# A change to a kernel

A Trainium2 kernel in raw Bass. Each change is traced through the code before it is run; then its result is given, and at the end why.

## The inputs

The reference program's inputs, by name, type and shape:

~~~text
x: float32 [16, 128, 512]
ctx_2048: float32 [16, 128, 512]
L0_xattn_Wq: float32 [512, 128]
L0_xattn_Wkv: float32 [1024, 128]
L0_xattn_Wout: float32 [128, 512]
L0_xattn_bout: float32 [128]
L0_ffn_w_gate: float32 [2048, 512]
L0_ffn_w_up: float32 [2048, 512]
L0_ffn_w_down: float32 [512, 2048]
L1_xattn_Wq: float32 [128, 128]
L1_xattn_bq: float32 [128]
L1_xattn_Wk: float32 [128, 128]
L1_xattn_bk: float32 [128]
L1_xattn_Wv: float32 [128, 128]
L1_xattn_bv: float32 [128]
L1_xattn_Wo: float32 [128, 128]
L1_xattn_bo: float32 [128]
L1_ffn_gate_weight: float32 [32, 512]
L1_ffn_gate_up_proj: float32 [32, 384, 512]
L1_ffn_down_proj: float32 [32, 512, 192]
L1_ffn_similarity: float32 [32, 32]
~~~

## The kernel

This version passes the check below. Parts that the changes do not touch are left out, as marked.

~~~python
import concourse.bass as bass
from concourse import mybir
from contextlib import ExitStack
F32 = mybir.dt.float32
F16 = mybir.dt.float16
BF16 = mybir.dt.bfloat16
U32 = mybir.dt.uint32
I32 = mybir.dt.int32
ACT = mybir.ActivationFunctionType
ALU = mybir.AluOpType
AX = mybir.AxisListType
P = 128
B, S, D = 16, 128, 512
KD = D // P
H = 8
DH0 = 64
DH1 = 16
# ... lines 18 to 27 left out
WS = 64.0
HS = 2.0 ** -10
def block_products(nc, out, pairs, start, stop):
    for n, (a, b) in enumerate(pairs):
        last = nc.tensor.matmul(out, a, b, start=start and n == 0, stop=stop and n == len(pairs) - 1)
    return last
# ... lines 34 to 40 left out
        block = ctx.enter_context(nc.Block())
# ... lines 42 to 58 left out
        def _(act):
            act.wait_ge(step, B + 1)
            act.activation(root[:, :], veps[:, :], ACT.Sqrt).then_inc(rooted, 1)
# ... lines 62 to 66 left out
        block = ctx.enter_context(nc.Block())
        @block.sync
        def _(sp):
            for src, raw, _, _ in items:
                sp.dma_start(raw, src).then_inc(loaded, 16)
            sp.wait_ge(loaded, 16 * len(items))
        @block.gpsimd
        def _(pool):
            pool.wait_ge(loaded, 16 * len(items))
            for _, raw, _, _ in items:
                pool.tensor_scalar(raw, raw, WS, None, ALU.mult).then_inc(scaled, 1)
        @block.scalar
        def _(act):
            for n, (_, raw, hi, _) in enumerate(items):
                act.wait_ge(scaled, n + 1)
                act.activation(hi, raw, ACT.Copy).then_inc(high, 1)
        @block.vector
        def _(dve):
            for n, (_, raw, hi, lo) in enumerate(items):
                dve.wait_ge(high, n + 1)
                dve.tensor_tensor(lo, raw, hi, ALU.subtract)
def prepare_attention(nc, tag, items, consts, ctx_load, pool_sets, vector_sets, stats, mv, rstd, x_in=None):
    with ExitStack() as ctx:
        sem = lambda n: ctx.enter_context(nc.semaphore(tag + n))
# ... lines 91 to 94 left out
        block = ctx.enter_context(nc.Block())
# ... lines 96 to 108 left out
        def _(pool):
            for place, value, _ in pool_sets[:2]:
                pool.memset(place, value).then_inc(zeroed, 1)
            pool.wait_ge(loaded, 16 * len(items))
            for _, raw, _, _ in items:
                pool.tensor_scalar(raw, raw, WS, None, ALU.mult).then_inc(scaled, 1)
            for place, value, _ in pool_sets[2:]:
                pool.memset(place, value).then_inc(zeroed, 1)
# ... lines 117 to 167 left out
def clear(nc, semaphores):
    with nc.Block() as block:
        @block.gpsimd
        def _(pool):
            nc.clear_and_free_semaphores(semaphores)
# ... lines 173 to 176 left out
def need(eng, sem, count):
    if not isinstance(count, int) or count > 0:
        eng.wait_ge(sem, count)
# ... lines 180 to 193 left out
def attention(nc, layer, x_all, stats, mv, rstd, d):
# ... lines 195 to 203 left out
    MR = 64 if L0 else 96
# ... lines 205 to 208 left out
    semaphores = []
    with ExitStack() as ctx:
        sb = lambda n, s, t: ctx.enter_context(nc.sbuf_tensor(f"a{layer}_{n}", s, t))
        sem = lambda n: semaphores.append(nc.alloc_semaphore(name=f"a{layer}_{n}")) or semaphores[-1]
        ps = lambda n, s: ctx.enter_context(nc.psum_tensor(f"a{layer}_{n}", s, F32))
# ... lines 214 to 216 left out
            wo = sb("wo", [P, KD, P], F32)
# ... lines 218 to 224 left out
            w_h, w_l = sb("w_h", [P, 5, P], F16), sb("w_l", [P, 5, P], F16)
            wo = sb("wo", [P, PAIRS, P], F32)
            vecs = sb("vecs", [P, 5], F32)
            bout = vecs[:, 4:5]
            bv = sb("bv", [P, P], F32)
            cos, sin = sb("cos", [P, D], F32), sb("sin", [P, D], F32)
            rot_a, rot_b = sb("rot_a", [P, 2, D], F32), sb("rot_b", [P, 2, D], F32)
            q_st, k_st = sb("q_st", [P, 2, H, D], F16), sb("k_st", [P, 2, H, D], F16)
            scratch = nc.dram_tensor("a1_scratch", (2, 4, P, D), F16, kind="Internal").ap()
        qk_h, qk_l = sb("qk_h", [P, NQK if L0 else 2, D], F16), sb("qk_l", [P, NQK if L0 else 2, D], F16)
# ... lines 235 to 238 left out
        ctx_in = sb("ctx_in", [P, D], F32)
        xn = sb("xn", [P, D], F32)
        xh, xl = sb("xh", [P, D], F16), sb("xl", [P, D], F16)
        ch, cl = sb("ch", [P, D], F16), sb("cl", [P, D], F16)
        negmax = sb("negmax", [P, 2, KD], F32)
        ident32 = sb("ident32", [P, P], F32)
        mask4 = sb("mask4", [KD, KD, P], F32)
        probs = sb("probs", [P, RAWS, KD, D], F32)
        p_h, p_l = sb("p_h", [P, 2, KD, D], F16), sb("p_l", [P, 2, KD, D], F16)
        sums = sb("sums", [P, 2, D], F32)
        plain = sb("plain", [P, 2, D], F32)
        heads_out = sb("heads_out", [P, PAIRS, D], F32)
        ps_max, ps_st, ps_o = ps("ps_max", [P, 2, D]), ps("ps_st", [P, 2, D]), ps("ps_o", [P, 2, D])
        ps_misc, ps_tr = ps("ps_misc", [P, D]), ps("ps_tr", [P, D])
# ... lines 253 to 258 left out
        words = lambda a: a.rearrange("p a k h n -> p (a k h) n").bitcast(U32)
        def first_context(sp):
            sp.dma_start(ctx_in[:, :], d["ctx"][0, :, :]).then_inc(ctx_loaded, 16)
# ... lines 262 to 287 left out
        block = ctx.enter_context(nc.Block())
        FIRST = 6
        def first_bank(t):
            return (ps_misc[:, :], ps_tr[:, :], ps_st[:, 0, :], ps_st[:, 1, :], ps_o[:, 0, :], ps_o[:, 1, :])[t % FIRST]
# ... lines 292 to 314 left out
            def load_context(n):
                src = d["ctx"][n, :, :] if isinstance(n, int) else d["ctx"][bass.ds(n, 1), :, :].rearrange("a p n -> p (a n)")
                sp.dma_start(ctx_in[:, :], src).then_inc(ctx_loaded, 16)
# ... lines 318 to 356 left out
            def split_inputs(n):
                need(pool, in_high, n + 1)
                need(pool, projected, TILES * n)
                pool.tensor_tensor(xl[:, :], xn[:, :], xh[:, :], ALU.subtract)
            def split_context():
                pool.tensor_tensor(cl[:, :], ctx_in[:, :], ch[:, :], ALU.subtract).then_inc(inputs_split, 1)
            def normalise(n, p):
                need(pool, recip, PAIRS * n + p + 1)
                if p == 0:
                    need(pool, out_proj, n)
                pool.tensor_tensor(heads_out[:, p, :], plain[:, p % 2, :], sums[:, p % 2, :], ALU.mult).then_inc(pair_done, 1)
# ... lines 368 to 370 left out
            def rotate(n, m):
                need(pool, rot_step, 4 * n + 2 * m + 2)
                pool.tensor_tensor(rot_a[:, m, :], rot_a[:, m, :], rot_b[:, m, :], ALU.add).then_inc(rotated, 1)
            def rotated_lows(n, m):
                need(pool, evac_high, 2 * n + m + 1)
                pool.tensor_tensor(qk_l[:, m, :], rot_a[:, m, :], qk_h[:, m, :], ALU.subtract).then_inc(lows, 1)
# ... lines 377 to 466 left out
            def transpose_maxima(batch, h):
                g = H * batch[0] + h
                need(pe, maxed, 4 * g + 4)
                need(pe, maxrow, g)
                nc.tensor.transpose(ps_tr[0:KD, 0:P], negmax[:, h % 2, :], ident32[:, :]).then_inc(tposed, 1)
# ... lines 472 to 503 left out
            def project_out(m):
                need(pe, pair_done, PAIRS * (m + 1))
                block_products(nc, ps_misc[:, :], [(wo[:, k, :], heads_out[:, k, :]) for k in range(PAIRS)], True, True).then_inc(out_proj, 1)
# ... lines 507 to 554 left out
            def rotated_high(n, m):
                need(act, rotated, 2 * n + m + 1)
                if m == 0:
                    need(act, stacked, 16 * STACKS * n)
                act.activation(qk_h[:, m, :], rot_a[:, m, :], ACT.Copy).then_inc(evac_high, 1)
# ... lines 560 to 566 left out
            def input_highs(n):
                need(act, normed, n + 1)
                need(act, ctx_loaded, 16 * n + 16)
                need(act, projected, TILES * n)
                act.activation(xh[:, :], xn[:, :], ACT.Copy)
                act.activation(ch[:, :], ctx_in[:, :], ACT.Copy).then_inc(in_high, 1)
            def exponential(batch, h, j):
                g = H * batch[0] + h
                need(act, p_split, KD * (g - RAWS) + j + 1)
                need(act, scores, 4 * g + j + 1)
                act.activation(probs[:, h % RAWS, j, :], ps_st[:, j % 2, :], ACT.Exp, scale=1.0 if L0 else DH1 ** -0.5).then_inc(exped, 1)
# ... lines 578 to 582 left out
            def take_out(n, h):
                if not L0 and h % 2 != 1:
                    return
                u = h if L0 else h // 2
                half = slice(64 * (u % 2), 64 * (u % 2) + 64)
                slot = (u // 2) % 2
                need(act, weighted, KD * (H * n + h) + KD)
                need(act, pair_done, PAIRS * n + u // 2 - 1)
                act.activation(sums[half, slot, :], ps_o[64:128, u % 2, :], ACT.Copy)
                act.activation(plain[half, slot, :], ps_o[0:64, u % 2, :], ACT.Copy).then_inc(o_out, 1)
# ... lines 593 to 629 left out
        def _(dve):
            def norm(n):
                need(dve, inputs_split, n)
                dve.tensor_scalar(xn[:, :], dynamic(x_all, n), dynamic(mv, n)[:, 0:1], dynamic(rstd, n),
                                  ALU.subtract, ALU.mult).then_inc(normed, 1)
            def maxima(batch, h, t):
                g = H * batch[0] + h
                need(dve, max_scores, 4 * g + t + 1)
                if t == 0:
                    need(dve, tposed, g - 1)
                dve.tensor_reduce(negmax[:, h % 2, t:t + 1], ps_max[:, t % 2, :], AX.X, ALU.max, negate=True).then_inc(maxed, 1)
            def maxima_rows(batch, h):
                n, par = batch
                need(dve, tposed, H * n + h + 1)
                dst = (q_hm if L0 else q_st)[MR:MR + KD, par, h, :].rearrange("p (a n) -> p a n", a=KD)
                dve.tensor_tensor(dst, ps_tr[0:KD, 0:P].unsqueeze(1).to_broadcast([KD, KD, P]), mask4[:, :, :], ALU.mult).then_inc(maxrow, 1)
            def tile_work(n, par, t, bank=ps_misc[:, :]):
# ... lines 647 to 656 left out
                if t < 4:
                    m = t // 2
                    need(dve, lows, 2 * n + m - 1)
                    table, dst = (sin, rot_b) if t % 2 else (cos, rot_a)
# ... lines 661 to 665 left out
            def invert(m, p, quarter):
                if quarter == 0:
                    need(dve, o_out, UNITS * m + 2 * p + 2)
                part = sums[:, p % 2, D // 4 * quarter:D // 4 * quarter + D // 4]
                ins = dve.reciprocal(part, part)
                if quarter == 3:
                    ins.then_inc(recip, 1)
            def add_residual(m):
                need(dve, out_proj, m + 1)
                xb = dynamic(x_all, m)
                dve.scalar_tensor_tensor(xb, ps_misc[:, :], bout if not L0 else bout[:, :], xb, ALU.add, ALU.add).then_inc(residual, 1)
                need(dve, residual, m + 1)
                dve.bn_stats(dynamic(stats, m), xb)
# ... lines 679 to 704 left out
            if not L0:
                dve.tensor_scalar(vecs[:, 0:4], vecs[:, 0:4], WS, None, ALU.mult).then_inc(bias_set, 1)
                dve.tensor_scalar(bv[:, :], bv[:, :], WS, None, ALU.mult).then_inc(bias_set, 1)
                dve.wait_ge(bias_set, 2)
# ... lines 709 to 721 left out
    clear(nc, semaphores)
def quantise_weights(nc, wq, means, d):
    N = KD * FF
    with ExitStack() as ctx:
        sb = lambda n, s, t: ctx.enter_context(nc.sbuf_tensor("qw_" + n, s, t))
        sem = lambda n: ctx.enter_context(nc.semaphore("qw_" + n))
# ... lines 728 to 733 left out
        loaded, step, one_set, summed = [sem(f"loaded{n}") for n in range(3)], sem("step"), sem("one_set"), sem("summed")
        block = ctx.enter_context(nc.Block())
        @block.sync
        def _(sp):
            for n, name in enumerate(("wgT", "wuT", "wdT")):
                sp.dma_start(raw[:, n, :].rearrange("p (k n) -> p k n", k=N // d[name].shape[1]),
                             d[name].rearrange("(k p) n -> p k n", p=P)).then_inc(loaded[n], 16)
            for n in range(3):
                sp.wait_ge(loaded[n], 16)
        @block.gpsimd
        def _(pool):
            pool.memset(ones[:, :], 1.0).then_inc(one_set, 1)
        @block.tensor
        def _(pe):
            pe.wait_ge(one_set, 1)
            for n in range(3):
                pe.wait_ge(step, 9 * n + 2)
                nc.tensor.matmul(total[:, n:n + 1], ones[:, :], psum_in[:, n:n + 1], start=True, stop=True).then_inc(summed, 1)
        @block.vector
        def _(dve):
            for n in range(3):
                at = [9 * n]
                def link(ins):
                    at[0] += 1
                    ins.then_inc(step, 1)
                    dve.wait_ge(step, at[0])
                dve.wait_ge(loaded[n], 16)
                w = raw[:, n, :]
                link(dve.tensor_reduce(part[:, n, :], w.rearrange("p (a b) -> p a b", a=P), AX.X, ALU.add, apply_absolute_value=True))
                link(dve.tensor_reduce(psum_in[:, n:n + 1], part[:, n, :], AX.X, ALU.add))
                dve.wait_ge(summed, n + 1)
                link(dve.tensor_scalar(means[:, n:n + 1], total[:, n:n + 1], 1.0 / (D * FF), Q_EPS, ALU.mult, ALU.max))
                link(dve.reciprocal(inv[:, n:n + 1], means[:, n:n + 1]))
                link(dve.tensor_scalar(w, w, inv[:, n:n + 1], 1.0, ALU.mult, ALU.min))
                link(dve.tensor_scalar(w, w, -1.0, MAGIC, ALU.max, ALU.add))
# ... lines 769 to 774 stand in the diff
    CH = (B // G) * NC_
    LAG = 19
    PREPARED_AT = (2, 6, 10, 14)
    HALF = FF // 2
    VECTOR_BLOCKS = (0, 2, 3)
    with ExitStack() as ctx:
        sb = lambda n, s, t: ctx.enter_context(nc.sbuf_tensor("f_" + n, s, t))
        sem = lambda n: ctx.enter_context(nc.semaphore("f_" + n))
        wq = sb("wq", [P, 3, KD * FF], BF16)
        means = sb("means", [P, 3], F32)
        quantise_weights(nc, wq, means, d)
        wg = wq[:, 0, :].rearrange("p (k n) -> p k n", k=KD)
        wu = wq[:, 1, :].rearrange("p (k n) -> p k n", k=KD)
        wd = wq[:, 2, :].rearrange("p (k n) -> p k n", k=NC_)
        had = sb("had", [P, NA, NA * P], F16)
        ones = sb("ones", [P, P], F32)
        ident32 = sb("ident32", [P, P], F32)
        xn = sb("xn", [P, 2, D], F32)
# ... lines 793 to 800 left out
        hh, hl = sb("hh", [P, 2, NC_, G * P], F16), sb("hl", [P, 2, NC_, G * P], F16)
# ... lines 802 to 809 left out
        ps_gu = ctx.enter_context(nc.psum_tensor("f_gu", [P, 2, G * P], F32))
        ps_qT = ctx.enter_context(nc.psum_tensor("f_ps_qT", [P, NC_ // 2, P], BF16))
        ps_misc = ctx.enter_context(nc.psum_tensor("f_misc", [P, D], F32))
        (const_in, const_set, had_set, shifted, normed, amax_step, amax_ready, x_rounded, xq_ready, diag_ready, x_tposed, xT_kept, spread, gs_ready,
         g_done, u_done, gate_scaled, silued, h_ready, paired, butterflied, high_done, low_done, f_done, peaked, peak_step, scale_ready, rounded,
         q_ready, q_tposed, qT_kept, y_done, y_added, nothing_set, lower_cleared) = (sem(n) for n in (
# ... lines 816 to 818 left out
        block = ctx.enter_context(nc.Block())
# ... lines 820 to 828 left out
        def next_tile(n):
            g, at = n // NC_ + 1, n % NC_
# ... lines 831 to 844 left out
        def _(sp):
            sp.dma_start(hb[:, :, :].rearrange("p a n -> p (a n)"), d["had"]).then_inc(const_in, 16)
            sp.dma_start(ident32[:, :], d["ident"]).then_inc(const_in, 16)
            sp.wait_ge(nothing_set, 1)
            for n in range(B):
                lower = y_tok[SEL * P * (B + n):SEL * P * (B + n + 1), :]
                sp.dma_start(lower.rearrange("(p k) (c n) -> p (k c) n", k=SEL, n=P), nothing[:, :].unsqueeze(1).to_broadcast([P, SEL * KD, P])).then_inc(lower_cleared, 16)
            sp.wait_ge(const_in, 32)
            sp.wait_ge(lower_cleared, 16 * B)
# ... lines 854 to 884 left out
        def _(pe):
            def transpose_tokens(k, downs):
# ... lines 887 to 891 left out
                for c in range(KD):
                    last = nc.tensor.transpose(xT[:, c, :], xq[:, k % 2, tokens(c)], ident[:, :])
                last.then_inc(x_tposed, 1)
            def spread_scales(g, downs):
# ... lines 896 to 898 left out
                for t in range(G):
                    last = nc.tensor.matmul(ps_misc[:, tokens(t)], ones[:, :], adiag[:, t, :], start=True, stop=True)
# ... lines 901 to 921 left out
            def transpose_quantised(i, half):
                pe.wait_ge(q_ready, 2 * i + half + 1)
                need(pe, qT_kept, 2 * i + half)
                for c in range(NC_ // 2):
                    at = HALF * half + P * c
                    last = nc.tensor.transpose(ps_qT[:, c, :], q[:, at:at + P], ident[:, :])
                last.then_inc(q_tposed, 1)
            def down(i, half, tiles, spreads):
# ... lines 930 to 934 left out
                last = block_products(nc, ps_misc[:, :], [(qT[:, NA * bb + a, :], wd[:, NB * a + bb, :]) for bb in (2 * half, 2 * half + 1) for a in range(NA)],
# ... lines 936 to 969 left out
            def normalise(k):
                act.wait_ge(shifted, 1)
                need(act, xq_ready, k - 1)
                act.activation(xn[:, k % 2, :], x_all[:, k, :], ACT.Identity, bias=shift[:, k:k + 1], scale=rstd[:, k, :]).then_inc(normed, 1)
# ... lines 974 to 1133 left out
def mixture_of_experts(nc, x_all, mv, rstd, ident, d, y_tok, out):
    T = B
    with ExitStack() as ctx:
        sb = lambda n, s, t: ctx.enter_context(nc.sbuf_tensor("m_" + n, s, t))
# ... lines 1138 to 1142 left out
        rows = nc.dram_tensor("m_rows", (T * P, 2 * D), F16, kind="Internal").ap()
        table = nc.dram_tensor("m_table", (E * CAP, 2), U32, kind="Internal").ap()
# ... lines 1145 to 1153 left out
    n, q, half = e
# ... lines 1155 to 1164 left out
        n, q, half = tile
        need(pool, scattered[q], 16 * SEL * half)
        pool.sem_inc(held, 1)
        at = TOPK * n + first
        pool.tensor_copy(idx_now[:, q, :], slot[:, at:at + SEL] if isinstance(n, int) else slot[:, bass.ds(at, SEL)]).then_inc(set_, 1)
        at = 2 * TOPK * n + 2 * first
# ... lines 1171 to 1179 left out
def route(nc, xT, comb, w8, slot, flags, rows, table, x_all, mv, rstd, ident, d):
    T, K = B, TOPK
    with ExitStack() as ctx:
        sb = lambda n, s, t: ctx.enter_context(nc.sbuf_tensor("r_" + n, s, t))
        sem = lambda n: ctx.enter_context(nc.semaphore("r_" + n))
        held = sem("waits_held")
        gw_h, gw_l = sb("gw_h", [P, KD * E], F16), sb("gw_l", [P, KD * E], F16)
        with nc.sbuf_tensor("r_gw_raw", [P, KD * E], F32) as raw:
            split_weights(nc, "r_", [(d["gate_w"], raw[:, :], gw_h[:, :], gw_l[:, :])])
        ident16 = sb("ident16", [P, P], F16)
        ident32 = sb("ident32", [P, P], F32)
        before = sb("before", [P, P], F32)
# ... lines 1192 to 1200 left out
        normed, high, split, tposed, kept, logit_done, logit_kept = (sem(n) for n in (
            "normed", "high", "split", "tposed", "kept", "logit_done", "logit_kept"))
        row_stored = [sem("row_stored0"), sem("row_stored1")]
        with nc.sbuf_tensor("r_xn", [P, 2, D], F32) as xn, nc.sbuf_tensor("r_xs", [P, 2, 2 * D], F16) as xs, \
                nc.psum_tensor("r_t", [P, 2, 2 * KD, P], F16) as ps_t, nc.psum_tensor("r_l", [P, 2, D], F32) as ps_l, nc.Block() as block:
# ... lines 1206 to 1298 left out
        probs = sb("probs", [P, T, E], F32)
# ... lines 1300 to 1331 left out
            def _(act):
                act.wait_ge(exp_in, 1)
                act.activation(expd[:, :, :], probs[:, :, :], ACT.Exp).then_inc(exp_done, 1)
            @block.gpsimd
            def _(pool):
                pool.wait_ge(slots_made, 1)
                scatter_tokens(pool, slot, places, table, idx_now, tok_now, set_upper, scattered_upper, held, 0)
                pool.wait_ge(slots_made, 2)
                pool.wait_ge(flagged, 1)
                with pool.If(lower_kept(pool, flags) > 0):
                    scatter_tokens(pool, slot, places, table, idx_now, tok_now, set_lower, scattered_lower, held, SEL)
# ... lines 1343 to 1464 left out
        sb = lambda n, s, t: ctx.enter_context(nc.sbuf_tensor("s_" + n, s, t))
        sem = lambda n: ctx.enter_context(nc.semaphore("s_" + n))
# ... lines 1467 to 1482 left out
        ident32 = sb("ident32", [P, P], F32)
# ... lines 1484 to 1489 left out
        block = ctx.enter_context(nc.Block())
# ... lines 1491 to 1710 left out
def combine_tokens(nc, flags, w8, y_tok, x_all, out):
    BUFS = 4
    with ExitStack() as ctx:
        sb = lambda n, s, t: ctx.enter_context(nc.sbuf_tensor("c_" + n, s, t))
        sem = lambda n: ctx.enter_context(nc.semaphore("c_" + n))
# ... lines 1716 to 1718 left out
        block = ctx.enter_context(nc.Block())
# ... lines 1720 to 1736 left out
        def _(dve):
            with dve.If(slots_suffice(dve, flags) > 0):
                def add(n, first, loaded_, partial_, added_):
                    dve.wait_ge(loaded_[n % BUFS], 16 * (n // BUFS) + 16)
                    for k in range(SEL):
                        at = TOPK * n + first + k
# ... lines 1743 to 1753 left out
        def _(act):
            with act.If(slots_suffice(act, flags) > 0):
                for n in range(B):
                    act.wait_ge(added, n + 1)
                    act.dma_start(out[n, :, :], x_all[:, n, :]).then_inc(stored, 16)
                act.wait_ge(stored, 16 * B)
def experts_on_all(nc, flags, xT, comb, x_all, d, out):
    T, TG = B, 4
    U = 2
# ... lines 1763 to 1765 left out
    GU = KD * 2 * DFF
    with ExitStack() as ctx:
        sb = lambda n, s, t: ctx.enter_context(nc.sbuf_tensor("e_" + n, s, t))
        sem = lambda n: ctx.enter_context(nc.semaphore("e_" + n))
        waits_held = sem("waits_held")
        raw = sb("raw", [P, GU + 2 * D], F32)
        w_h, w_l = sb("w_h", [P, U, GU + 2 * D], F16), sb("w_l", [P, U, GU + 2 * D], F16)
# ... lines 1773 to 1775 left out
        ps_gu = ctx.enter_context(nc.psum_tensor("e_gu", [P, 6, D], F32))
# ... lines 1777 to 1781 left out
        block = ctx.enter_context(nc.Block())
# ... lines 1783 to 1818 left out
        def _(pe):
            with pe.If(slots_suffice(pe, flags) < 1):
                pe.sem_inc(y_done, C_Y)
                def gate_up(n, s):
# ... lines 1823 to 1826 left out
                    for m in range(3):
# ... lines 1828 to 1832 left out
                        last = block_products(nc, ps_gu[:, 3 * p + m, :], pairs, True, True)
                    last.then_inc(gu_done, 1)
                def down(n, s):
                    u, p = s // TG, s % 2
                    pe.wait_ge(h_split, n + 1 + C2)
                    for t in range(4):
# ... lines 1839 to 1843 left out
                        block_products(nc, ps_y[:, t % 2, :], pairs, True, True).then_inc(y_done, 1)
# ... lines 1845 to 1853 left out
        def _(act):
            with act.If(slots_suffice(act, flags) < 1):
                def weight_highs(e, u):
# ... lines 1857 to 1859 left out
                    act.activation(w_h[:, u, :], raw[:, :], ACT.Copy, scale=WS).then_inc(highed, 1)
                def turn(it, last):
                    for s in range(NS):
# ... lines 1863 to 1866 left out
                        act.activation(sg[LO, p, 1, :], ps_gu[0:DB, 3 * p + 1, :], ACT.Silu, scale=1 / WS).then_inc(silued, 1)
# ... lines 1868 to 1875 left out
        def _(dve):
            with dve.If(slots_suffice(dve, flags) < 1):
# ... lines 1878 to 1880 left out
                def weight_lows(e, u):
                    dve.wait_ge(highed, e + 1)
                    dve.scalar_tensor_tensor(w_l[:, u, :], raw[:, :], WS, w_h[:, u, :], ALU.mult, ALU.subtract).then_inc(w_split, 1)
                def add(n, s):
                    for t in range(4):
# ... lines 1886 to 1889 left out
                        dve.scalar_tensor_tensor(x_all[:, tile, :], ps_y[:, t % 2, :], w, x_all[:, tile, :], ALU.mult, ALU.add).then_inc(y_added, 1)
                expert = [0]
                def turn(it, last):
                    expert[0] = U * it
                    for s in range(NS):
# ... lines 1895 to 1899 left out
                        dve.scalar_tensor_tensor(h[LO, p, 1, :], ps_gu[LO, 3 * p + 1, :], 1 / WS, sg[LO, p, 1, :], ALU.mult, ALU.mult).then_inc(h_made, 1)
# ... lines 1901 to 1903 left out
                        if s > 0:
                            add(n - 1, s - 1)
                    add(NS * it + NS - 1, NS - 1)
                weight_lows(0, 0)
                with dve.Fori(0, E // U - 1) as it:
                    turn(it, False)
                turn(E // U - 1, True)
def build(nc, d, out):
    with ExitStack() as ctx:
        sb = lambda n, s, t: ctx.enter_context(nc.sbuf_tensor(n, s, t))
        x_all = sb("x_all", [P, B, D], F32)
        stats = sb("stats", [P, B, 6], F32)
        mv = sb("mv", [P, B, 2], F32)
        rstd = sb("rstd", [P, B], F32)
        ident = sb("ident", [P, P], BF16)
        y_tok = nc.dram_tensor("m_y_tok", (2 * SEL * B * P, D), F32, kind="Internal").ap()
        rstd3 = rstd[:, :].unsqueeze(2)
# ... lines 1921 to 1927 stand in the diff
    a = {k: np.asarray(v) for k, v in inp.items()}
    col = lambda v: v.reshape(-1, 1)
    half = DH1 // 2
    swap = np.arange(P).reshape(H, 2, half)[:, ::-1, :].reshape(-1)
    arr = {
        "x": a["x"], "ctx": a["ctx_2048"],
# ... lines 1934 to 1940 stand in the diff
        "sim": a["L1_ffn_similarity"],
    }
    g = a["L1_ffn_gate_up_proj"]
    order = np.concatenate([np.arange(P), np.arange(P, DFF), np.arange(DFF + P, 2 * DFF), np.arange(DFF, DFF + P)])
    arr["guT"] = g[:, order, :].transpose(0, 2, 1)
    arr["dnT"] = a["L1_ffn_down_proj"].transpose(0, 2, 1)
    inv_freq = (1.0 / np.float32(10000.0) ** (np.arange(0, DH1, 2, dtype=np.float32) / np.float32(DH1))).astype(np.float32)
    f = np.arange(D, dtype=np.float32)[:, None] * inv_freq[None, :]
    pos = np.tile(np.concatenate([f, f], axis=-1).T, (H, 1)).astype(np.float64)
    sign = np.tile(np.concatenate([-np.ones(half), np.ones(half)]), H)[:, None]
    arr["cos"] = (np.cos(pos) / WS).astype(np.float32)
    arr["sin"] = (sign * np.sin(pos) / WS).astype(np.float32)
    arr["mask4"] = (np.eye(KD)[:, :, None] * np.ones(P) / WS).astype(np.float32)
    arr["before"] = np.triu(np.ones((P, P), dtype=np.float32), 1)
    arr["ident"] = np.eye(P, dtype=np.float32)
# ... lines 1956 to 1975 left out
~~~

## The check

Each version is built for the chip and then run in the instruction-level simulator with its race detector on. The run must end, and the outputs must be finite and agree with the reference within bounds. A version can fail by a data race, a semaphore race, a deadlock, NaN or inf, wrong values, a read of memory that it has not written, or a refusal by the build. The simulator fills memory that was never written with NaN and refuses most reads of bytes that still belong to an earlier tile.

## Change 1, to the kernel above

~~~diff
--- before.py
+++ after.py
@@ -769,6 +769,388 @@
                 link(dve.tensor_scalar(wq[:, n, :], w, -MAGIC, None, ALU.add))
                 at[0] += 2
                 dve.sem_inc(step, 2)
+def rotary_attention(nc, x_all, stats, mv, rstd, d):
+    STEPS = 32
+    RING = 3
+    AHEAD = 24
+    HG = 4
+    MR = 96
+    M = 2 * DH1
+    NAMES = ["wq1T", "wq1pT", "wk1T", "wk1pT", "wv1T"]
+    GROUPS = 2 * B
+    AT_VALUES, AT_OUT = 3, 26
+    AT_TILES = {16: 0, 18: 1, 20: 2, 22: 3}
+    semaphores = []
+    with ExitStack() as ctx:
+        sb = lambda n, s, t: ctx.enter_context(nc.sbuf_tensor("a1_" + n, s, t))
+        sem = lambda n: semaphores.append(nc.alloc_semaphore(name="a1_" + n)) or semaphores[-1]
+        ps = lambda n, s: ctx.enter_context(nc.psum_tensor("a1_" + n, s, F32))
+        w_h, w_l = sb("w_h", [P, 5, P], F16), sb("w_l", [P, 5, P], F16)
+        w_raw = sb("w_raw", [P, 5, P], F32)
+        wo = sb("wo", [P, 2, P], F32)
+        vecs = sb("vecs", [P, 5], F32)
+        bv = sb("bv", [P, P], F32)
+        cos, sin = sb("cos", [P, D], F32), sb("sin", [P, D], F32)
+        ident32 = sb("ident32", [P, P], F32)
+        rot_a, rot_b = sb("rot_a", [P, 2, D], F32), sb("rot_b", [P, 2, D], F32)
+        qk_h, qk_l = sb("qk_h", [P, 2, D], F16), sb("qk_l", [P, 2, D], F16)
+        q_st, k_st = sb("q_st", [P, RING, H, D], F16), sb("k_st", [P, RING, H, D], F16)
+        values = sb("values", [P, 2, KD, H, M], F32)
+        ctx_in, xn = sb("ctx_in", [P, D], F32), sb("xn", [P, D], F32)
+        xh, xl = sb("xh", [P, D], F16), sb("xl", [P, D], F16)
+        ch, cl = sb("ch", [P, D], F16), sb("cl", [P, D], F16)
+        negmax = sb("negmax", [P, 2, KD * HG], F32)
+        max_rows = sb("max_rows", [KD * HG, 2, P], F16)
+        probs = sb("probs", [P, 3, HG, D], F32)
+        plain = sb("plain", [P, 2, D], F32)
+        compact = sb("compact", [P, 2, HG * D // P], F32)
+        inverse = sb("inverse", [P, 2, D], F32)
+        heads_out = sb("heads_out", [P, 2, D], F32)
+        halves_d = nc.dram_tensor("a1_dram_halves", (2, 4, P, D), F16, kind="Internal").ap()
+        sums_d = nc.dram_tensor("a1_dram_sums", (2, HG, D), F32, kind="Internal").ap()
+        inverse_d = nc.dram_tensor("a1_dram_inverse", (2, HG, D), F32, kind="Internal").ap()
+        ps_max, ps_st, ps_o = ps("ps_max", [P, 2, D]), ps("ps_st", [P, 2, D]), ps("ps_o", [P, 2, D])
+        ps_misc, ps_tr = ps("ps_misc", [P, D]), ps("ps_tr", [P, D])
+        (ctx_loaded, bias_set, normed, in_high, inputs_split, projected, rot_step, rotated, evac_high, lows, ring_set, ones_set,
+         max_scores, maxed, tposed, maxrow, rows_in, scores, exped, v_sum, weighted, kept, sums_out, compact_in, recip, inverse_out, inverse_in,
+         normalised, out_proj, residual) = (sem(n) for n in (
+             "ctx_loaded bias_set normed in_high inputs_split projected rot_step rotated evac_high lows ring_set ones_set "
+             "max_scores maxed tposed maxrow rows_in scores exped v_sum weighted kept sums_out compact_in recip inverse_out inverse_in "
+             "normalised out_proj residual").split())
+        spilled, stacked = ([sem(f"{n}_{t}") for t in "qk"] for n in ("spilled", "stacked"))
+        words = lambda a: a.rearrange("p a h n -> p (a h) n").bitcast(U32)
+        def first_context(sp):
+            sp.dma_start(ctx_in[:, :], d["ctx"][0, :, :]).then_inc(ctx_loaded, 16)
+        prepare_attention(
+            nc, "a1_", [(d[n], w_raw[:, k, :], w_h[:, k, :], w_l[:, k, :]) for k, n in enumerate(NAMES)],
+            [(ident32[:, :], d["ident"]), (wo[:, :, :], d["wo1T"].rearrange("(k p) n -> p k n", p=P)), (cos[:, :], d["cos"]), (sin[:, :], d["sin"]),
+             (bv[:, :], d["bv1"].to_broadcast([P, P]))]
+            + [(vecs[:, n:n + 1], d[name]) for n, name in enumerate(["bq1", "bq1p", "bk1", "bk1p", "bo1"])],
+            first_context,
+            [(words(k_st[:, 0:2, :, :]), 0, 0), (values[:, :, :, :, DH1:M].rearrange("p a k h n -> p (a k h) n"), WS, 0), (inverse[:, :, :], 0.0, 0)],
+            [(words(q_st[:, 0:2, :, :]), 0, 0), (words(k_st[MR:MR + KD, 0:2, :, :]), 0x54005400, 1)], stats, mv, rstd[:, :, 0])
+        block = ctx.enter_context(nc.Block())
+        def first_bank(i):
+            return (ps_misc[:, :], ps_tr[:, :], ps_st[:, 0, :], ps_st[:, 1, :], ps_o[:, 0, :], ps_o[:, 1, :])[i % 6]
+        @block.sync
+        def _(sp):
+            def load_context(n):
+                need(sp, inputs_split, n)
+                sp.dma_start(ctx_in[:, :], d["ctx"][n, :, :]).then_inc(ctx_loaded, 16)
+            def spill(n, m):
+                need(sp, lows, 2 * n + m + 1)
+                need(sp, stacked[m], 48 * (n - 1))
+                sp.dma_start(halves_d[n % 2, 2 * m, :, :], qk_h[:, m, :]).then_inc(spilled[m], 16)
+                sp.dma_start(halves_d[n % 2, 2 * m + 1, :, :], qk_l[:, m, :]).then_inc(spilled[m], 16)
+            def stack(n, m):
+                if n == 2 and m == 0:
+                    sp.wait_ge(ring_set, 2)
+                need(sp, scores, STEPS * (n - RING + 1))
+                need(sp, spilled[m], 32 * n + 32)
+                dst, order = ((q_st, (0, 1, 0)), (k_st, (0, 0, 1)))[m]
+                for r, half in enumerate(order):
+                    sp.dma_start(dst[DH1 * r:DH1 * r + DH1, n % RING, :, :],
+                                 halves_d[n % 2, 2 * m + half, :, :].rearrange("(h c) n -> c h n", c=DH1)).then_inc(stacked[m], 16)
+            def place_maxima(g):
+                n, heads = g // 2, slice(HG * (g % 2), HG * (g % 2) + HG)
+                sp.wait_ge(maxrow, g + 1)
+                for a in range(KD):
+                    sp.dma_start(q_st[MR + a:MR + a + 1, n % RING, heads, P * a:P * a + P],
+                                 max_rows[HG * a:HG * a + HG, g % 2, :]).then_inc(rows_in, 16)
+            def store_sums(g):
+                sp.wait_ge(kept, g + 1)
+                need(sp, compact_in, 16 * (g - 1))
+                for hh in range(HG):
+                    at = M * hh + DH1
+                    sp.dma_start(sums_d[g % 2, hh:hh + 1, :], plain[at:at + 1, g % 2, :]).then_inc(sums_out, 16)
+            def load_compact(g):
+                sp.wait_ge(sums_out, 16 * HG * (g + 1))
+                need(sp, inverse_out, 16 * (g - 1))
+                sp.dma_start(compact[:, g % 2, :], sums_d[g % 2, :, :].rearrange("h (p n) -> (h p) n", n=HG * D // P)).then_inc(compact_in, 16)
+            def store_inverse(g):
+                sp.wait_ge(recip, g + 1)
+                need(sp, inverse_in, 16 * HG * (g - 1))
+                sp.dma_start(inverse_d[g % 2, :, :].rearrange("h (p n) -> (h p) n", n=HG * D // P), compact[:, g % 2, :]).then_inc(inverse_out, 16)
+            def spread_inverse(g):
+                sp.wait_ge(inverse_out, 16 * (g + 1))
+                need(sp, normalised, g - 1)
+                for hh in range(HG):
+                    sp.dma_start(inverse[M * hh:M * hh + DH1, g % 2, :], inverse_d[g % 2, hh:hh + 1, :].to_broadcast([DH1, D])).then_inc(inverse_in, 16)
+            def halves(n):
+                for m in range(2):
+                    spill(n, m)
+                for m in range(2):
+                    stack(n, m)
+            load_context(1)
+            halves(0)
+            place_maxima(0)
+            load_context(2)
+            halves(1)
+            for n in range(B):
+                for g in (2 * n, 2 * n + 1):
+                    late = g % 2 == 1
+                    if g > 0:
+                        store_sums(g - 1)
+                        load_compact(g - 1)
+                    if g + 1 < GROUPS:
+                        place_maxima(g + 1)
+                    if late and n + 2 < B:
+                        spill(n + 2, 0)
+                    if g > 0:
+                        store_inverse(g - 1)
+                        spread_inverse(g - 1)
+                    if not late and 0 < n and n + 2 < B:
+                        load_context(n + 2)
+                    if late and n + 2 < B:
+                        stack(n + 2, 0)
+                        spill(n + 2, 1)
+                        stack(n + 2, 1)
+            store_sums(GROUPS - 1)
+            load_compact(GROUPS - 1)
+            store_inverse(GROUPS - 1)
+            spread_inverse(GROUPS - 1)
+            sp.wait_ge(ctx_loaded, 16 * B)
+            for m in range(2):
+                sp.wait_ge(stacked[m], 48 * B)
+            sp.wait_ge(rows_in, 16 * KD * GROUPS)
+            sp.wait_ge(inverse_in, 16 * HG * GROUPS)
+        @block.gpsimd
+        def _(pool):
+            def split_inputs(n):
+                need(pool, in_high, n + 1)
+                need(pool, projected, 5 * n)
+                pool.tensor_tensor(xl[:, :], xn[:, :], xh[:, :], ALU.subtract)
+                pool.tensor_tensor(cl[:, :], ctx_in[:, :], ch[:, :], ALU.subtract).then_inc(inputs_split, 1)
+            def rotate(n, m):
+                need(pool, rot_step, 4 * n + 2 * m + 2)
+                pool.tensor_tensor(rot_a[:, m, :], rot_a[:, m, :], rot_b[:, m, :], ALU.add).then_inc(rotated, 1)
+            def rotated_lows(n, m):
+                need(pool, evac_high, 2 * n + m + 1)
+                need(pool, spilled[m], 32 * n)
+                pool.tensor_tensor(qk_l[:, m, :], rot_a[:, m, :], qk_h[:, m, :], ALU.subtract).then_inc(lows, 1)
+            def normalise(g):
+                pool.wait_ge(inverse_in, 16 * HG * (g + 1))
+                need(pool, out_proj, g // 2)
+                pool.tensor_tensor(heads_out[:, g % 2, :], plain[:, g % 2, :], inverse[:, g % 2, :], ALU.mult).then_inc(normalised, 1)
+            split_inputs(0)
+            for m in range(2):
+                rotate(0, m)
+                rotated_lows(0, m)
+            split_inputs(1)
+            pool.memset(words(q_st[:, 2:3, :, :]), 0).then_inc(ring_set, 1)
+            pool.memset(words(k_st[:, 2:3, :, :]), 0).then_inc(ring_set, 1)
+            for m in range(2):
+                rotate(1, m)
+                rotated_lows(1, m)
+            for n in range(B):
+                if n + 2 < B:
+                    split_inputs(n + 2)
+                if n > 0:
+                    normalise(2 * n - 1)
+                if n + 2 < B:
+                    for m in range(2):
+                        rotate(n + 2, m)
+                        rotated_lows(n + 2, m)
+                normalise(2 * n)
+            normalise(GROUPS - 1)
+        @block.tensor
+        def _(pe):
+            def project(n, t, bank):
+                need(pe, inputs_split, n + 1)
+                if t < 4:
+                    a, al = (xh, xl) if t < 2 else (ch, cl)
+                    last = block_products(nc, bank, [(w_h[:, t, :], a[:, :]), (w_h[:, t, :], al[:, :]), (w_l[:, t, :], a[:, :])], True, True)
+                else:
+                    for m in range(KD):
+                        c = slice(P * m, P * m + P)
+                        last = block_products(nc, bank[:, c], [(ch[:, c], w_h[:, 4, :]), (ch[:, c], w_l[:, 4, :]), (cl[:, c], w_h[:, 4, :])],
+                                              True, True)
+                last.then_inc(projected, 1)
+            def max_product(i):
+                n, g, t, hh = i // STEPS, i // 16, i % 16 // HG, i % HG
+                if i % STEPS == 0:
+                    for m in range(2):
+                        pe.wait_ge(stacked[m], 48 * (n + 1))
+                need(pe, maxed, i - 1)
+                h = HG * (g % 2) + hh
+                nc.tensor.matmul(ps_max[:, i % 2, :], q_st[0:MR, n % RING, h, P * t:P * t + P], k_st[0:MR, n % RING, h, :],
+                                 start=True, stop=True).then_inc(max_scores, 1)
+            def transpose_maxima(g):
+                pe.wait_ge(maxed, 16 * g + 16)
+                need(pe, maxrow, g)
+                nc.tensor.transpose(ps_tr[0:KD * HG, 0:P], negmax[:, g % 2, :], ident32[:, :]).then_inc(tposed, 1)
+            def max_step(i):
+                max_product(i)
+                if i % 16 == 15:
+                    transpose_maxima(i // 16)
+            def score_product(s):
+                n, g, j, hh = s // STEPS, s // 16, s % 16 // HG, s % HG
+                if s % 16 == 0:
+                    pe.wait_ge(rows_in, 16 * KD * (g + 1))
+                if s == 2 * STEPS:
+                    pe.wait_ge(ones_set, 1)
+                need(pe, exped, s - 1)
+                h = HG * (g % 2) + hh
+                nc.tensor.matmul(ps_st[:, s % 2, :], k_st[0:MR + KD, n % RING, h, P * j:P * j + P], q_st[0:MR + KD, n % RING, h, :],
+                                 start=True, stop=True).then_inc(scores, 1)
+            def weigh_values(a):
+                n, g, j = a // 8, a // KD, a % KD
+                pe.wait_ge(exped, HG * a + HG)
+                if j == 0:
+                    need(pe, kept, g - 1)
+                    pe.wait_ge(v_sum, n + 1)
+                for hh in range(HG):
+                    h = HG * (g % 2) + hh
+                    last = nc.tensor.matmul(ps_o[M * hh:M * hh + M, g % 2, :], values[:, n % 2, j, h, :], probs[:, a % 3, hh, :],
+                                            start=j == 0, stop=j == KD - 1)
+                last.then_inc(weighted, 1)
+            def project_out(n):
+                pe.wait_ge(normalised, 2 * n + 2)
+                block_products(nc, ps_misc[:, :], [(wo[:, k, :], heads_out[:, k, :]) for k in range(2)], True, True).then_inc(out_proj, 1)
+            for t in range(5):
+                project(0, t, first_bank(t))
+            for t in range(4):
+                if t > 0:
+                    pe.wait_ge(rot_step, t)
+                project(1, t, first_bank(5 + t))
+            for i in range(AHEAD):
+                if i == 0:
+                    pe.wait_ge(rot_step, 8)
+                    pe.wait_ge(v_sum, 1)
+                max_step(i)
+            for s in range(STEPS * B):
+                n, r = s // STEPS, s % STEPS
+                score_product(s)
+                if s + AHEAD < STEPS * B:
+                    max_step(s + AHEAD)
+                if s % HG == 1 and s > HG:
+                    weigh_values(s // HG - 1)
+                if r == AT_VALUES and n + 1 < B:
+                    need(pe, residual, n - 1)
+                    project(n + 1, 4, ps_misc[:, :])
+                if r in AT_TILES and n + 2 < B:
+                    t = AT_TILES[r]
+                    if t == 0:
+                        pe.wait_ge(v_sum, n + 2)
+                    else:
+                        pe.wait_ge(rot_step, 4 * (n + 2) + t)
+                    project(n + 2, t, ps_misc[:, :])
+                if r == AT_OUT and n > 0:
+                    pe.wait_ge(rot_step, 4 * min(B, n + 3))
+                    pe.wait_ge(v_sum, min(B, n + 2))
+                    need(pe, residual, n - 1)
+                    project_out(n - 1)
+            weigh_values(STEPS * B // HG - 1)
+            pe.wait_ge(residual, B - 1)
+            project_out(B - 1)
+        @block.scalar
+        def _(act):
+            def input_highs(n):
+                need(act, normed, n + 1)
+                need(act, ctx_loaded, 16 * n + 16)
+                need(act, projected, 5 * n)
+                act.activation(xh[:, :], xn[:, :], ACT.Copy)
+                act.activation(ch[:, :], ctx_in[:, :], ACT.Copy).then_inc(in_high, 1)
+            def rotated_high(n, m):
+                need(act, rotated, 2 * n + m + 1)
+                need(act, spilled[m], 32 * n)
+                act.activation(qk_h[:, m, :], rot_a[:, m, :], ACT.Copy).then_inc(evac_high, 1)
+            def exponential(s):
+                need(act, scores, s + 1)
+                need(act, weighted, s // HG - 2)
+                act.activation(probs[:, s // HG % 3, s % HG, :], ps_st[:, s % 2, :], ACT.Exp, scale=DH1 ** -0.5).then_inc(exped, 1)
+            def take_out(g):
+                act.wait_ge(weighted, KD * g + KD)
+                need(act, normalised, g - 1)
+                act.activation(plain[:, g % 2, :], ps_o[:, g % 2, :], ACT.Copy).then_inc(kept, 1)
+            input_highs(0)
+            rotated_high(0, 0)
+            rotated_high(0, 1)
+            input_highs(1)
+            rotated_high(1, 0)
+            rotated_high(1, 1)
+            for s in range(STEPS * B):
+                n, r = s // STEPS, s % STEPS
+                exponential(s)
+                if s % 16 == 3 and s > 16:
+                    take_out(s // 16 - 1)
+                if r == 8 and n + 2 < B:
+                    input_highs(n + 2)
+                if r in (21, 25) and n + 2 < B:
+                    rotated_high(n + 2, r == 25)
+            take_out(GROUPS - 1)
+        @block.vector
+        def _(dve):
+            def norm(n):
+                need(dve, inputs_split, n)
+                dve.tensor_scalar(xn[:, :], x_all[:, n, :], mv[:, n, 0:1], rstd[:, n, :], ALU.subtract, ALU.mult).then_inc(normed, 1)
+            def rotation_part(n, t, bank):
+                m = t // 2
+                dve.wait_ge(projected, 5 * n + t + 1 if n < 2 else 5 * n + t + 1)
+                need(dve, lows, 2 * n + m - 1)
+                table, dst = (sin, rot_b) if t % 2 else (cos, rot_a)
+                dve.scalar_tensor_tensor(dst[:, m, :], bank, vecs[:, t:t + 1], table[:, :], ALU.add, ALU.mult).then_inc(rot_step, 1)
+            def add_bias(n, bank):
+                dve.wait_ge(projected, 5 * n + 5)
+                need(dve, weighted, 8 * (n - 1))
+                dve.tensor_tensor(values[:, n % 2, :, :, 0:DH1], bank.rearrange("p (k h d) -> p k h d", k=KD, h=H),
+                                  bv[:, :].rearrange("p (h d) -> p h d", h=H).unsqueeze(1).to_broadcast([P, KD, H, DH1]), ALU.add).then_inc(v_sum, 1)
+            def maxima(i):
+                g = i // 16
+                dve.wait_ge(max_scores, i + 1)
+                if i % 16 == 0:
+                    need(dve, tposed, g - 1)
+                dve.tensor_reduce(negmax[:, g % 2, i % 16:i % 16 + 1], ps_max[:, i % 2, :], AX.X, ALU.max, negate=True).then_inc(maxed, 1)
+            def keep_rows(g):
+                dve.wait_ge(tposed, g + 1)
+                need(dve, rows_in, 16 * KD * (g - 1))
+                dve.tensor_scalar(max_rows[:, g % 2, :], ps_tr[0:KD * HG, 0:P], 1 / WS, None, ALU.mult).then_inc(maxrow, 1)
+            def max_step(i):
+                if i % 16 == 2 and i > 16:
+                    keep_rows(i // 16 - 1)
+                maxima(i)
+            def invert(g):
+                dve.wait_ge(compact_in, 16 * (g + 1))
+                dve.reciprocal(compact[:, g % 2, :], compact[:, g % 2, :]).then_inc(recip, 1)
+            def add_residual(n):
+                dve.wait_ge(out_proj, n + 1)
+                xb = x_all[:, n, :]
+                dve.scalar_tensor_tensor(xb, ps_misc[:, :], vecs[:, 4:5], xb, ALU.add, ALU.add).then_inc(residual, 1)
+                dve.wait_ge(residual, n + 1)
+                dve.bn_stats(stats[:, n, :], xb)
+            norm(0)
+            dve.tensor_scalar(vecs[:, 0:4], vecs[:, 0:4], WS, None, ALU.mult).then_inc(bias_set, 1)
+            dve.tensor_scalar(bv[:, :], bv[:, :], WS, None, ALU.mult).then_inc(bias_set, 1)
+            dve.wait_ge(bias_set, 2)
+            for t in range(4):
+                rotation_part(0, t, first_bank(t))
+            add_bias(0, first_bank(4))
+            norm(1)
+            for t in range(4):
+                rotation_part(1, t, first_bank(5 + t))
+            dve.wait_ge(ring_set, 2)
+            dve.memset(words(k_st[MR:MR + KD, 2:3, :, :]), 0x54005400).then_inc(ones_set, 1)
+            for i in range(AHEAD):
+                max_step(i)
+            for s in range(STEPS * B):
+                n, r = s // STEPS, s % STEPS
+                if s + AHEAD < STEPS * B:
+                    max_step(s + AHEAD)
+                elif s + AHEAD == STEPS * B + 2:
+                    keep_rows(GROUPS - 1)
+                if s % 16 == 10 and s > 16:
+                    invert(s // 16 - 1)
+                if r == AT_VALUES + 1 and n + 1 < B:
+                    add_bias(n + 1, ps_misc[:, :])
+                if r == 5 and n + 2 < B:
+                    norm(n + 2)
+                if r - 1 in AT_TILES and n + 2 < B:
+                    rotation_part(n + 2, AT_TILES[r - 1], ps_misc[:, :])
+                if r == AT_OUT + 1 and n > 0:
+                    add_residual(n - 1)
+            invert(GROUPS - 1)
+            add_residual(B - 1)
+    clear(nc, semaphores)
 def ternary_ffn(nc, x_all, stats, mv, rstd, ident, d, y_tok):
     G = 4
     NA, NB = 4, 4
@@ -1921,7 +2303,7 @@
         attention(nc, 0, x_all, stats, mv, rstd3, d)
         layer_norm_scales(nc, "ln1_", stats, mv, rstd)
         ternary_ffn(nc, x_all, stats, mv, rstd3, ident, d, y_tok)
-        attention(nc, 1, x_all, stats, mv, rstd3, d)
+        rotary_attention(nc, x_all, stats, mv, rstd3, d)
         layer_norm_scales(nc, "ln3_", stats, mv, rstd)
         mixture_of_experts(nc, x_all, mv, rstd3, ident, d, y_tok, out)
 def host_layout(np, inp):
@@ -1934,7 +2316,7 @@
         "wq0T": a["L0_xattn_Wq"].T, "wkv0T": a["L0_xattn_Wkv"].T, "wout0T": a["L0_xattn_Wout"].T, "bout0": col(a["L0_xattn_bout"]),
         "wgT": a["L0_ffn_w_gate"].T, "wuT": a["L0_ffn_w_up"].T, "wdT": a["L0_ffn_w_down"].T,
         "wq1T": a["L1_xattn_Wq"].T, "wq1pT": a["L1_xattn_Wq"][swap].T, "wk1T": a["L1_xattn_Wk"].T, "wk1pT": a["L1_xattn_Wk"][swap].T,
-        "wv1T": a["L1_xattn_Wv"].T, "wo1T": a["L1_xattn_Wo"].T.reshape(H // 2, 1, 2 * DH1, P).repeat(2, axis=1).reshape(2 * P, P),
+        "wv1T": a["L1_xattn_Wv"].T, "wo1T": np.concatenate([a["L1_xattn_Wo"].T.reshape(H, DH1, P), np.zeros((H, DH1, P), np.float32)], axis=1).reshape(2 * P, P),
         "bq1": col(a["L1_xattn_bq"]), "bq1p": col(a["L1_xattn_bq"][swap]), "bk1": col(a["L1_xattn_bk"]), "bk1p": col(a["L1_xattn_bk"][swap]),
         "bv1": a["L1_xattn_bv"].reshape(1, -1), "bo1": col(a["L1_xattn_bo"]),
         "gate_w": a["L1_ffn_gate_weight"].T.reshape(KD, P, E).transpose(1, 0, 2).reshape(P, KD * E),
~~~

### Trace

1. Hunk 1 adds `rotary_attention`. It has `q_st`/`k_st` rings of 3, `probs` of 3, and two-slot `values`, `negmax`, `max_rows`, `plain`, `compact`, `inverse` and `heads_out`. Its DRAM scratch is `halves_d`, `sums_d` and `inverse_d`. It fills eight PSUM banks: `ps_max`, `ps_st` and `ps_o` two each, plus `ps_misc` and `ps_tr`. Hunk 2 calls it for layer 1. Hunk 3 lays out `wo1T` as 16 rows per head followed by 16 zero rows.

2. Layout. `ps_o[M * hh:M * hh + M]` starts at partitions 0/32/64/96. The PSUM page of the Trainium skill clears written bits per bank and quadrant, so the four `start=j == 0` groups in one bank do not disturb each other. Row 32hh+16 holds 64 times the sum, because `values[..., DH1:M]` is `WS`; numerators carry 64 too. `inverse` is 0 on padding rows, which `wo` also zeroes. Values agree.

3. Maxima. Column `i % 16` is 4t+hh, so transposed row 4a+hh is what `max_rows[HG * a:HG * a + HG]` takes. It is divided by 64 and multiplied by 0x5400 = 64.0 in `k_st`. Slots 0 and 1 are set in preparation; slot 2 is set through `ring_set` and `ones_set`, with waits before `stack(2,0)` and s=64. No unset row is read.

4. Space. `q_st`+`k_st` take 48 KiB, `probs` 24, `x_all` 32, and the rest about 53. That is well under 208 KiB.

5. First banks. Tiles of batch 1 use banks 5,6,7,8 mod 6 = 5,0,1,2. The waits `rot_step` 1, 2 and 3 free banks 0, 1 and 2. `rot_step` 8 and `v_sum` 1 precede the first `max_step`. Closed.

6. `ps_misc` in the middle: r=3 waits `residual` n-1, r=16 waits `v_sum` n+2, r=18..22 wait `rot_step`, and r=26 waits `rot_step` 4(n+3). Each reader is finished before the next write.

7. Deadlock? At batch n, r=26, PE needs `normalised` 2n. Group 2n-1 is spread in SP iteration 2n. `spill(n+2, 0)` needs `lows` 2n+5, which Pool makes after `normalise(2n - 1)`, already possible. `stack(n+2, 1)` needs only `scores` 32n and the spill, before i=32n+64. At the start, `place_maxima(0)` needs i=18, below `AHEAD`. No cycle appears.

8. Shared DMA semaphores. The DMA page says two DMAs in flight on one semaphore can satisfy a wait meant for the first, and that one queue does not order completion. Does each later batch of DMAs start only after the earlier one finished?
 - `stacked[m]`: `stack(n+2)` follows `place_maxima(2n+2)`, whose maxima needed `stacked[m]` 48(n+2). `halves(1)` follows `place_maxima(0)`. Closed.
 - `rows_in`: `keep_rows(g+1)` runs at s=16g+10, beyond PE's wait `rows_in` 64(g+1) at s=16g. Closed.
 - `spilled[m]`: `stack` waits the full 32n+32. `sums_out`: `load_compact` waits the full count. `inverse_out`: `spread_inverse` waits it. `compact_in`: `recip` closes it. `ctx_loaded`: `inputs_split` closes it.

9. `inverse_in` remains. `spread_inverse(g)` issues four DMAs (64 counts), and Pool waits `pool.wait_ge(inverse_in, 16 * HG * (g + 1))`. Is spread g complete before spread g+1 issues? The waits are `need(sp, normalised, g - 1)`, which for spread g+1 is `normalised` ≥ g, meaning groups up to g-1. `store_inverse(g+1)` needs `inverse_in` 64g, also groups up to g-1. Neither includes g.

10. Odd g=2n-1 to even 2n: before spread(2n), SP runs `spill(n+2, 0)`, needing `lows` 2n+5. Pool makes that after `normalise(2n - 1)`, which waited on spread 2n-1. Closed while n+2 < B.

11. Even g=2n to odd 2n+1, in SP iteration 2n+2. `spill(n+2, 1)` lies between, but its `rotated_lows` comes before `normalise(2n)` on Pool. `store_sums(2n+1)` needs `kept` 2n+2; that `take_out` needs `normalised` 2n, not 2n+1. `place_maxima(2n+3)` needs `keep_rows` at s=32n+42. PE there needs `exped` 32n+41, behind `take_out(2n+1)` only. PE's `normalised` 2n+2 wait comes at batch n+1, r=26, later. DVE's `norm(n+3)` at r=5 needs `inputs_split` n+3, made by `split_inputs(n+2)` before `normalise(2n)`. `recip` 2n+2 adds nothing from Pool. `load_context(n+3)` comes after the spread. Nothing closes this.

12. Run n=0. Spread(0) issues in iteration 1, raising `inverse_in` toward 64. Iteration 2 does `store_inverse(1)` with `inverse_in` 0 (skipped), then spread(1) with `normalised` 0 (skipped). The DMAs of group 1 target the same semaphore, while Pool's `normalise(0)` waits for 64. For example 60 counts of spread(0) plus 4 of spread(1) meet it. No dependency proves spread(0) landed. This recurs for each even g, and at the tail g=29 to 30 also loses its spill.

13. Data consequence: `normalise(0)` reads `inverse[:, 0, :]`, and its only order after spread(0) is that ambiguous wait. `store_inverse(2)` overwriting `inverse_d[0]` after `inverse_in` ≥ 64 has the same weakness. In a timed run spread(0) would normally finish long before, so values would stay right.

14. Remaining places: `probs` slot a%3 waits `weighted` a-2. `values` waits `weighted` 8(n-1). The `plain` rewrite waits `normalised` g-1, and `store_sums` reads are behind that chain. `ps_tr` waits `maxrow`. These hold. The `place_maxima` copy pairs shapes [1,4,128] and [4,128], equal element counts; the printed lines do not settle the builder's view.

15. Weighing: the one structural fault is `inverse_in`, whose wait two in-flight groups can meet. It belongs to the semaphore rules and is first met at `normalise(0)` against spread(1). A detector working on ordering rather than timing should report it. The forecast is a semaphore race; the doubt is whether same-queue DMAs are treated as ordered there.

Verdict before the run: it fails with a semaphore race (chance of passing: 35 in 100).

### Result

The version passed the check. It also gave the right result on a Trainium2 chip.

## Why change 1 passed

A near version failed with a semaphore race:

~~~text
SemaphoreRace: SP (I-10717) waits for semaphore $164 a1_spilled >= 32, which can be met by SP (I-10711) (incremented it to 16), SP (I-10712) (incremented it to 32) and also by SP (I-10714) (incremented it to 48), SP (I-10715) (incremented it to 64): on hardware the wait may pass after either.
~~~

From that version to this one (the hunks that bear on the fault; one other is left out):

~~~diff
--- before.py
+++ after.py
@@ -812,10 +812,11 @@
         ps_max, ps_st, ps_o = ps("ps_max", [P, 2, D]), ps("ps_st", [P, 2, D]), ps("ps_o", [P, 2, D])
         ps_misc, ps_tr = ps("ps_misc", [P, D]), ps("ps_tr", [P, D])
-        (ctx_loaded, bias_set, normed, in_high, inputs_split, projected, rot_step, rotated, evac_high, lows, spilled, stacked, ring_set, ones_set,
+        (ctx_loaded, bias_set, normed, in_high, inputs_split, projected, rot_step, rotated, evac_high, lows, ring_set, ones_set,
          max_scores, maxed, tposed, maxrow, rows_in, scores, exped, v_sum, weighted, kept, sums_out, compact_in, recip, inverse_out, inverse_in,
          normalised, out_proj, residual) = (sem(n) for n in (
-             "ctx_loaded bias_set normed in_high inputs_split projected rot_step rotated evac_high lows spilled stacked ring_set ones_set "
+             "ctx_loaded bias_set normed in_high inputs_split projected rot_step rotated evac_high lows ring_set ones_set "
              "max_scores maxed tposed maxrow rows_in scores exped v_sum weighted kept sums_out compact_in recip inverse_out inverse_in "
              "normalised out_proj residual").split())
+        spilled, stacked = ([sem(f"{n}_{t}") for t in "qk"] for n in ("spilled", "stacked"))
         words = lambda a: a.rearrange("p a h n -> p (a h) n").bitcast(U32)
         def first_context(sp):
@@ -839,16 +840,16 @@
             def spill(n, m):
                 need(sp, lows, 2 * n + m + 1)
-                need(sp, stacked, 96 * (n - 2) + 48 * m + 48)
-                sp.dma_start(halves_d[n % 2, 2 * m, :, :], qk_h[:, m, :]).then_inc(spilled, 16)
-                sp.dma_start(halves_d[n % 2, 2 * m + 1, :, :], qk_l[:, m, :]).then_inc(spilled, 16)
+                need(sp, stacked[m], 48 * (n - 1))
+                sp.dma_start(halves_d[n % 2, 2 * m, :, :], qk_h[:, m, :]).then_inc(spilled[m], 16)
+                sp.dma_start(halves_d[n % 2, 2 * m + 1, :, :], qk_l[:, m, :]).then_inc(spilled[m], 16)
             def stack(n, m):
                 if n == 2 and m == 0:
                     sp.wait_ge(ring_set, 2)
                 need(sp, scores, STEPS * (n - RING + 1))
-                need(sp, spilled, 64 * n + 32 * m + 32)
+                need(sp, spilled[m], 32 * n + 32)
                 dst, order = ((q_st, (0, 1, 0)), (k_st, (0, 0, 1)))[m]
                 for r, half in enumerate(order):
                     sp.dma_start(dst[DH1 * r:DH1 * r + DH1, n % RING, :, :],
-                                 halves_d[n % 2, 2 * m + half, :, :].rearrange("(h c) n -> c h n", c=DH1)).then_inc(stacked, 16)
+                                 halves_d[n % 2, 2 * m + half, :, :].rearrange("(h c) n -> c h n", c=DH1)).then_inc(stacked[m], 16)
             def place_maxima(g):
                 n, heads = g // 2, slice(HG * (g % 2), HG * (g % 2) + HG)
@@ -925,5 +927,5 @@
             def rotated_lows(n, m):
                 need(pool, evac_high, 2 * n + m + 1)
-                need(pool, spilled, 64 * (n - 1) + 32 * m + 32)
+                need(pool, spilled[m], 32 * n)
                 pool.tensor_tensor(qk_l[:, m, :], rot_a[:, m, :], qk_h[:, m, :], ALU.subtract).then_inc(lows, 1)
             def normalise(g):
@@ -968,5 +970,6 @@
                 n, g, t, hh = i // STEPS, i // 16, i % 16 // HG, i % HG
                 if i % STEPS == 0:
-                    pe.wait_ge(stacked, 96 * (n + 1))
+                    for m in range(2):
+                        pe.wait_ge(stacked[m], 48 * (n + 1))
                 need(pe, maxed, i - 1)
                 h = HG * (g % 2) + hh
@@ -1051,5 +1054,5 @@
             def rotated_high(n, m):
                 need(act, rotated, 2 * n + m + 1)
-                need(act, spilled, 64 * (n - 1) + 32 * m + 32)
+                need(act, spilled[m], 32 * n)
                 act.activation(qk_h[:, m, :], rot_a[:, m, :], ACT.Copy).then_inc(evac_high, 1)
             def exponential(s):
~~~

The tightest place is `inverse_in`. For even g, and for the odd g = 27 and 29, no wait that passes through Pool's `normalise(g)` orders `spread_inverse(g)` before `spread_inverse(g + 1)`, since `need(sp, normalised, g - 1)` reaches one group too few. For the earlier odd g, step 10's chain through `lows` does order them. A later DMA supplies the order. SP issues `load_compact(g + 1)` after `spread_inverse(g)`, and `invert(g + 1)` waits for its full count in `dve.wait_ge(compact_in, 16 * (g + 1))`. SP then holds at `sp.wait_ge(recip, g + 1)` before the next spread.

That load covers 128 partitions, so all 16 engines. The rule comes from the DMA skill page: an engine's semaphore increment lands only after every earlier write from that engine. A full `compact_in` therefore means that the previous spread has landed. That the checker credits the same chain is likely; no message says so.

The near version lacked such a link. `spill(0, 0)` and `spill(0, 1)` both incremented one `spilled`, with no completed wait between them, and `stack(0, 0)` waited for 32. The message names increments to 16 and 32, and also to 48 and 64. With `spilled[m]`, only `spill(0, 0)` can feed `need(sp, spilled[m], 32 * n + 32)` for m = 0. `spill(1, 0)` is issued after that wait. `stacked[m]` separates the q and k stacks likewise.

The trace in hindsight. Step 11 went wrong. It says "`recip` 2n+2 adds nothing from Pool" and "Nothing closes this", assuming that only a chain through Pool's `normalise` could order the two spreads. The DMA behind `recip` was not followed: `load_compact(g + 1)` stands after `spread_inverse(g)` in SP's program, and its full count is awaited before `store_inverse(g + 1)`. With the strongly ordered increment, that closes every pair.

Step 12's mixture of 60 counts from spread(0) and 4 from spread(1) is therefore impossible, and its tail case 29 to 30 is closed by `load_compact(30)`. Step 12 also missed 27 to 28, which has no spill either (n = 14, so n + 2 = B); `load_compact(28)` closes it. Step 13's weakness in `inverse_d` falls with it, and so does the finding in step 15. Step 8 quoted the page's warning that completion is not FIFO, but not its rule on increments across a full set of engines. For `spilled[m]` it cited only the full 32n+32 wait. A full count alone was also present in the near version; the separate semaphore is what matters.

To carry over. When several HWDGE DMAs that each use all 16 engines share a semaphore, look for a later DMA on the same queue that also uses all 16 engines and whose full count is awaited before the next batch is issued. If no such wait or other completion chain exists and a wait asks for the count of the first batch only, as with the two back-to-back spills, use separate semaphores.
